# A change to a kernel

A Trainium2 kernel in raw Bass. Each change is traced through the code before it is run; then its result is given, and at the end why.

## The inputs

From the reference program:

~~~python
kernel_name = 'mk_seq_preln_d2_jaxref_r8_a4e663'
~~~

The reference program's inputs, by name, type and shape:

~~~text
L0_attn_x: float32 [4, 512, 512]
L0_attn_attn_qkvw: float32 [512, 1536]
L0_attn_attn_qkvb: float32 [1536]
L0_attn_attn_ow: float32 [512, 512]
L0_attn_attn_ob: float32 [512]
L0_ffn_q_scales: float32 [512, 16]
L0_ffn_q_vals: int32 [512, 16, 32]
L0_ffn_bias: float32 [512]
L1_attn_wq: float32 [512, 512]
L1_attn_wk: float32 [512, 512]
L1_attn_wv: float32 [512, 512]
L1_attn_wo: float32 [512, 512]
L1_ffn_k0: bool [512, 512]
L1_ffn_s0: float32 []
L1_ffn_k1: bool [512, 512]
L1_ffn_s1: float32 []
L1_ffn_k2: bool [512, 512]
L1_ffn_s2: float32 []
~~~

## The kernel

This version passes the check below. Parts that the changes do not touch are left out, as marked.

~~~python
from contextlib import ExitStack
import numpy as np
import concourse.bass as bass
from concourse import mybir
B, T, C = 4, 512, 512
HEADS = 32
HD = C // HEADS
P = 128
KT = C // P
QT = T // P
TILES = B * QT
GROUPS = B * KT
GH = P // HD
QH = 4
PARTS = 3
NEG = -1e30
SCALE = HD ** -0.5
# ... lines 18 to 26 stand in the diff
F32 = mybir.dt.float32
F32R = mybir.dt.float32r
BF16 = mybir.dt.bfloat16
I32 = mybir.dt.int32
U8 = mybir.dt.uint8
AX_X = mybir.AxisListType.X
IDENT, MASK_S, MASK_ST = 0, P, 2 * P
COS, SIN, NSIN = 3 * P, 3 * P + QT, 3 * P + 2 * QT
# ... lines 35 to 50 left out
def wait(eng, sem, value):
    if not (isinstance(value, int) and value <= 0):
        eng.wait_ge(sem, value)
# ... lines 54 to 56 left out
class Memory:
    def __init__(self, nc, ctx, tag, side="left"):
        self.nc, self.ctx, self.tag, self.side, self.sems = nc, ctx, tag, side, []
    def sb(self, name, shape, dt=F32):
        return self.ctx.enter_context(self.nc.sbuf_tensor(f"{self.tag}_{name}", shape, dt, side=self.side))
    def bank(self, name):
        return self.ctx.enter_context(self.nc.psum_tensor(f"{self.tag}_{name}", [P, 512], F32))
    def sem(self, name):
        s = self.ctx.enter_context(self.nc.semaphore(f"{self.tag}_{name}"))
        self.sems.append(s)
        return s
    def clear_sems(self):
        with self.nc.Block() as block:
            @block.sync
            def _(sp):
                for s in self.sems:
                    sp.sem_clear(s)
def three_pass(pe, out, lhs_hi, lhs_lo, rhs_hi, rhs_lo, first, last):
    pe.matmul(out, lhs_hi, rhs_hi, start=first, stop=False)
    pe.matmul(out, lhs_hi, rhs_lo, start=False, stop=False)
    return pe.matmul(out, lhs_lo, rhs_hi, start=False, stop=last)
def over_batches(eng, tile):
    for qt in range(QT):
        tile(0, qt, True, True)
    with eng.Fori(1, B - 1) as b:
        for qt in range(QT):
# ... lines 83 to 94 stand in the diff
    with ExitStack() as ctx:
        m = Memory(nc, ctx, f"pre{layer}")
        if not rope:
            w_raw = m.sb("w_raw", [P, 2, KT, C])
            bias = m.sb("bias", [P, W3])
        eps = m.sb("eps", [P, 1])
# ... lines 101 to 106 left out
        std = m.sb("std", [P, 2, 1])
        rstd = m.sb("rstd", [P, 2, 1])
        qk = m.sb("qk", [P, 2, 2, C])
        turned = m.sb("turned", [P, 2, C])
        rest = m.sb("rest", [P, 2, C])
        parts = m.sb("parts", [P, 2, 2, PARTS, KT, 2 * P], BF16)
        xT_bank = m.bank("xT")
        out_bank = [m.bank(n) for n in ("q", "k", "v")]
        qkT_bank = [m.bank("qT"), m.bank("kT")]
        w_in = [m.sem(f"w_in{i}") for i in range(2)]
        bias_in, x_in = m.sem("bias_in"), m.sem("x_in")
        eps_set, w_hi_done, w_lo_done = m.sem("eps_set"), m.sem("w_hi_done"), m.sem("w_lo_done")
        ln_step, std_done, xn_done = m.sem("ln_step"), m.sem("std_done"), m.sem("xn_done")
        xT_done, xh_done, xl_done = m.sem("xT_done"), m.sem("xh_done"), m.sem("xl_done")
        mm_done = [m.sem(f"mm_{n}") for n in "qkv"]
        turn_done = [m.sem(f"turn_{n}") for n in "qk"]
        ev_done = [m.sem(f"evac_{n}") for n in "qkv"]
        qkT_done = [m.sem(f"{n}T_done") for n in "qk"]
        h_done = [m.sem(f"{n}h_done") for n in "qk"]
# ... lines 126 to 132 stand in the diff
        def vslice(b, kt):
            return V[:, bass.ds(b * (QT * C), QT * C)].rearrange("p (g k c) -> p g k c", g=KT, k=QT)[:, :, kt, :]
        with nc.Block() as block:
            @block.sync
            def _(sp):
                if not rope:
                    def load_x(j):
                        wait(sp, x_in, 16 * j)
# ... lines 141 to 150 stand in the diff
                    sp.dma_start(bias[:, :], io["L0_attn_attn_qkvb"].to_broadcast([P, W3])).then_inc(bias_in, 16)
                    load_weights(2)
                    for j in range(2, TILES):
                        load_x(j)
                with sp.Fori(0, B) as b:
                    for pair in range(2):
                        for n in range(2):
                            sp.wait_ge(l_done[n], 4 * b + 2 * pair + 2)
                            for part in range(PARTS):
                                dst = parts_dram[bass.ds(4 * b, KT), n, part, :, pair * 256:pair * 256 + 256]
# ... lines 161 to 167 stand in the diff
                    act.wait_ge(ln_step, 3 * j + 2)
                    act.activation(std[:, par, :], mean_var[:, par, 1:2], ACT.Sqrt, bias=eps[:, 0:1])\
                       .then_inc(std_done, 1)
# ... lines 171 to 215 stand in the diff
                def ln(j, par):
                    if layer == 0:
                        gated_wait(dve, gate, x_in, 16 * j + 16)
                    dve.bn_stats(stats[:, par, :], xtile(j)).then_inc(ln_step, 1)
# ... lines 220 to 222 left out
                    dve.reciprocal(rstd[:, par, :], std[:, par, :]).then_inc(ln_step, 1)
                    dve.wait_ge(ln_step, 3 * j + 3)
                    wait(dve, xT_done, j - 1)
                    dve.tensor_scalar(xn[:, par, :], xtile(j), mean_var[:, par, 0:1], rstd[:, par, 0:1],
                                      ALU.subtract, ALU.mult).then_inc(xn_done, 1)
# ... lines 228 to 231 left out
                def evacuate(b, kt, n):
                    j = 4 * b + kt
                    par = kt % 2
                    dve.wait_ge(mm_done[n], j + 1)
                    if n == 2:
                        dve.tensor_tensor(vslice(b, kt), out_bank[2][:, :].rearrange("p (g c) -> p g c", g=KT),
                                          bias[:, 2 * C:3 * C].rearrange("p (g c) -> p g c", g=KT), ALU.add)\
                           .then_inc(ev_done[2], 1)
                    elif not rope:
                        dve.tensor_tensor(qk[:, n, par, :], out_bank[n][:, :], bias[:, n * C:(n + 1) * C], ALU.add)\
                           .then_inc(ev_done[n], 1)
                    else:
                        dve.wait_ge(turn_done[n], j + 1)
                        x = out_bank[n][:, :].rearrange("p (i e) -> p e i", e=2)
                        t = turned[:, n, :].rearrange("p (i e) -> p e i", e=2)
                        o = qk[:, n, par, :].rearrange("p (i e) -> p e i", e=2)
                        dve.scalar_tensor_tensor(o[:, 0, :], x[:, 1, :], const[:, NSIN + kt:NSIN + kt + 1],
                                                 t[:, 0, :], ALU.mult, ALU.add)
                        dve.scalar_tensor_tensor(o[:, 1, :], x[:, 0, :], const[:, SIN + kt:SIN + kt + 1],
                                                 t[:, 1, :], ALU.mult, ALU.add).then_inc(ev_done[n], 1)
                def split(b, kt, n):
                    j = 4 * b + kt
                    pair, at = kt // 2, kt % 2 * P
                    piece = rest[:, n, :].rearrange("p (g t) -> p g t", g=KT)
                    dve.wait_ge(h_done[n], j + 1)
                    dve.tensor_tensor(piece, qkT_bank[n][:, :].rearrange("p (g t) -> p g t", g=KT),
                                      parts[:, pair, n, 0, :, at:at + P], ALU.subtract).then_inc(r_done[n], 1)
                    dve.wait_ge(m_done[n], j + 1)
                    dve.tensor_tensor(parts[:, pair, n, 2, :, at:at + P], piece,
                                      parts[:, pair, n, 1, :, at:at + P], ALU.subtract).then_inc(l_done[n], 1)
                def tile(b, kt, next_x, next_ln):
                    j = 4 * b + kt
# ... lines 264 to 290 stand in the diff
                def x_transpose(j, par):
                    pe.wait_ge(xn_done, j + 1)
                    wait(pe, xl_done, j)
                    for k in range(KT):
                        t = pe.transpose(xT_bank[:, k * P:(k + 1) * P], xn[:, par, k * P:(k + 1) * P], ident)
# ... lines 296 to 304 stand in the diff
                    mm.then_inc(mm_done[n], 1)
                def qk_transpose(j, par, n):
                    pe.wait_ge(ev_done[n], j + 1)
                    wait(pe, r_done[n], j)
                    for g in range(KT):
                        t = pe.transpose(qkT_bank[n][:, g * P:(g + 1) * P], qk[:, n, par, g * P:(g + 1) * P], ident)
                    t.then_inc(qkT_done[n], 1)
                def tile(b, kt, next_x, _):
                    j, par = 4 * b + kt, kt % 2
                    first = isinstance(j, int) and j == 0
                    if next_x and not first:
                        x_transpose(j + 1, 1 - par)
                    pe.wait_ge(xl_done, j + 1)
# ... lines 318 to 329 stand in the diff
    pool.wait_ge(step, n + 1)
    pool.tensor_tensor(lo, raw, hi, ALU.subtract).then_inc(step, 1)
    pool.wait_ge(step, n + 2)
def token_tile(heads, b, qt):
    return heads[:, bass.ds(b * (QT * C), QT * C)].rearrange("p (g q c) -> p g q c", g=KT, q=QT)[:, :, qt, :]
class Post0Weights:
    def __init__(self, nc, stack):
        m = Memory(nc, stack, "post0w")
        self.hi = m.sb("w_hi", [P, 2, KT, C], F32R)
        self.lo = m.sb("w_lo", [P, 2, KT, C], F32R)
# ... lines 340 to 342 left out
        self.raw = m.sb("w_raw", [P, 2, KT, C])
# ... lines 344 to 347 left out
    def load(self, sp, io):
        sp.dma_start(self.raw[:, 0, :, :], io["L0_attn_attn_ow"].rearrange("(k p) n -> p k n", p=P)).then_inc(self.w_in[0], 16)
        sp.dma_start(self.codes[:, :, :], io["L0_ffn_q_vals"].rearrange("(k p) n -> p k n", p=P)).then_inc(self.w_in[1], 16)
# ... lines 351 to 355 left out
        for n, name in enumerate(("L0_attn_attn_ob", "L0_ffn_bias")):
            sp.dma_start(self.bias[:, n, :], io[name].to_broadcast([P, C])).then_inc(self.w_in[2], 16)
# ... lines 358 to 374 left out
class Post1Weights:
    def __init__(self, nc, stack):
        m = Memory(nc, stack, "post1w")
        self.hi = m.sb("w_hi", [P, KT, C], F32R)
        self.lo = m.sb("w_lo", [P, KT, C], F32R)
# ... lines 380 to 384 left out
        self.raw = m.sb("w_raw", [P, KT, C])
# ... lines 386 to 388 left out
    def load(self, sp, io):
        sp.dma_start(self.raw[:, :, :], io["L1_attn_wo"].rearrange("(k p) n -> p k n", p=P)).then_inc(self.w_in[0], 16)
        for n in range(3):
            sp.dma_start(self.bits[:, n, :, :], io[f"L1_ffn_k{n}"].rearrange("(k p) n -> p k n", p=P))\
              .then_inc(self.w_in[1], 16)
            sp.dma_start(self.s_in[:, n:n + 1], io[f"L1_ffn_s{n}"].to_broadcast([P, 1])).then_inc(self.w_in[1], 16)
    def prepare(self, pool, part, const):
        if part == 0:
            pool.wait_ge(self.w_in[0], 16)
            split_by_pool(pool, self.hi[:, :, :], self.lo[:, :, :], self.raw[:, :, :], self.step, 0)
            pool.wait_ge(self.w_in[1], 96)
            pool.tensor_scalar(self.s2x[:, :], self.s_in[:, :], 2.0, None, ALU.mult)
        for n in ((), (0,), (1, 2))[part]:
            for k in range(KT):
# ... lines 403 to 409 stand in the diff
    with ExitStack() as stack:
        m = Memory(nc, stack, f"att{layer}", "right")
        q_rows = m.sb("q_rows", [P, 4, QH, T], BF16)
        k_rows = m.sb("k_rows", [P, 4, QH, T], BF16)
        v_group = m.sb("v_group", [P, 2, QT, GH, 2 * HD])
# ... lines 415 to 427 left out
        else:
            s_banks = stack.enter_context(nc.psum_tensor(f"att{layer}_s", [P, QT, 512], F32))
# ... lines 430 to 439 left out
        qk_in = [m.sem(f"qk_in{i}") for i in range(4)]
        s_tile, s_max = m.sem("s_tile"), m.sem("s_max")
        part_step, parts_ready, maxT_done = m.sem("part_step"), m.sem("parts_ready"), m.sem("maxT_done")
        max_copied = m.sem("max_copied")
        max_in = [m.sem(f"max_in{i}") for i in range(2)]
# ... lines 445 to 451 stand in the diff
            return st_bank[slot % ST_BANKS], slot - last
        def loads(t, par):
            return 8 * QK_DMAS * (t - par) + 16 * QK_DMAS
        post.stage(m)
        a_in = m.sem("a_in")
        with nc.Block() as block:
# ... lines 458 to 464 left out
                for t in range(head + 2 * pairs, GROUPS):
                    group(t, t % 2)
            @block.sync
# ... lines 468 to 478 stand in the diff
                        sp.dma_start(q_rows[QK_ROWS + part:QK_ROWS + part + 1, 2 * par + quad, :, :],
                                     max_rows[part * QH:(part + 1) * QH, quad, :]).then_inc(max_in[quad], 16)
                def group(t, par):
                    static = isinstance(t, int)
                    place_max(2 * t + 1, par, 1)
                    if not static or t + 2 < GROUPS:
                        sp.wait_ge(st_tile, 16 * (2 * t + 1))
                        load(t + 2, par, 0)
                    if not static or t + 1 < GROUPS:
                        place_max(2 * t + 2, 1 - par, 0)
                    if not static or t + 2 < GROUPS:
                        sp.wait_ge(st_tile, 16 * (2 * t + 2))
                        load(t + 2, par, 1)
# ... lines 492 to 499 stand in the diff
                    sp.dma_start(post.a_tile[:, qt, :].rearrange("p (g c) -> p g c", g=KT),
                                 token_tile(heads, 0, qt)).then_inc(a_in, 16)
                sp.wait_ge(a_in, 32)
            @block.gpsimd
            def _(pool):
                for par in range(2):
                    pool.memset(v_group[:, par, :, :, :], 1.0).then_inc(ones_set, 1)
                for buf in range(4):
                    pool.wait_ge(ones_set, 2 + buf)
                    pool.memset(k_rows[QK_ROWS:MAX_ROWS, buf, :, :], -1.0).then_inc(ones_set, 1)
# ... lines 510 to 512 left out
                def max_split(v, quad):
                    pool.wait_ge(s_max, 16 * (v + 1))
                    wait(pool, maxT_done, v)
# ... lines 516 to 526 left out
                def group(t, par):
                    wait(pool, pv_done, STEPS * (t - 1))
                    src = heads[:, bass.ds(t * C, C)].rearrange("p (k h d) -> p k h d", k=QT, h=GH)
# ... lines 530 to 543 left out
            def _(dve):
                dve.tensor_copy(identb[:, :], const[:, IDENT:IDENT + P]).then_inc(consts_set, 1)
                dve.tensor_copy(maskb[:, :, :], const[:, MASK_S:MASK_S + 2 * P].rearrange("p (a c) -> p a c", a=2))\
                   .then_inc(consts_set, 1)
                def head_max(v, quad, h):
                    for i in range(0, QT, SPAN):
                        qt = S_ORDER[i]
                        dve.wait_ge(s_tile, 16 * v + 4 * h + with_bank(i))
                        src = s_bank[qt] if causal else s_banks[:, qt:qt + SPAN, :]
                        dve.reduce_max(row_max[:, quad, qt:qt + SPAN, h:h + 1], src, AX_X)\
                           .then_inc(s_max, SPAN)
                def normalize(v, t, quad):
                    dve.wait_ge(oT_done, v + 1)
                    o = t_bank[:, :].rearrange("p (q h d) -> p q h d", q=QT, h=QH)
                    dve.reciprocal(sums[:, :, :], o[:, :, :, HD]).then_inc(sums_done, 1)
# ... lines 559 to 562 left out
                    dve.tensor_tensor(dst, o[:, :, :, 0:HD], inv, ALU.mult).then_inc(ctx_done, 1)
# ... lines 564 to 577 left out
            def _(act):
                def copy_max(v, quad):
                    act.wait_ge(maxT_done, v + 1)
                    act.activation(max_rows[:, quad, :], t_half[0:PARTS * QH, 0:T], ACT.Copy).then_inc(max_copied, 1)
# ... lines 582 to 584 left out
                def group(t, par):
                    first = isinstance(t, int) and t == 0
# ... lines 587 to 606 left out
            def _(pe):
# ... lines 608 to 639 left out
                def max_transpose(v):
                    pe.wait_ge(parts_ready, v + 1)
                    wait(pe, max_copied, v)
                    wait(pe, ctx_done, v - 2)
# ... lines 644 to 647 left out
                def out_transpose(v, maxima):
                    pe.wait_ge(o_copied, v + 1)
                    pe.wait_ge(max_copied, maxima)
                    wait(pe, ctx_done, v)
# ... lines 652 to 655 left out
                def group(t, par):
                    first = isinstance(t, int) and t == 0
                    last = isinstance(t, int) and t + 1 == GROUPS
                    for s in range(STEPS):
                        quad = s // QT
                        if s % QT == 0:
                            if not last:
                                pe.wait_ge(qk_in[2 * (1 - par) + quad], loads(t + 1, 1 - par))
                            pe.wait_ge(max_in[quad], 16 * PARTS * (t + 1))
# ... lines 665 to 683 left out
                for quad in range(2):
                    pe.wait_ge(qk_in[quad], loads(0, 0))
# ... lines 686 to 694 left out
def fetch_outputs(sp, heads, a_tile, b, qt, a_in, aT_done):
    j = QT * b + qt
    wait(sp, aT_done, j - 1)
# ... lines 698 to 701 left out
def low_part(dve, out, bank, high):
    return dve.tensor_tensor(out, bank, high, ALU.subtract)
def post0_phase(nc, io, X, heads, const, weights, qkv):
    w_hi, w_lo, bias, a_tile = weights.hi, weights.lo, weights.bias, weights.a_tile
    with ExitStack() as stack:
        m = Memory(nc, stack, "post0")
        eps = m.sb("eps", [P, 1])
# ... lines 709 to 711 left out
        xT_hi = m.sb("xT_hi", [P, 2, C], F32R)
        xT_lo = m.sb("xT_lo", [P, 2, C], F32R)
        xn = m.sb("xn", [P, 2, C])
        stats = m.sb("stats", [P, 6])
# ... lines 716 to 722 stand in the diff
        eps_set, next_in, next_split = m.sem("eps_set"), m.sem("next_in"), m.sem("next_split")
        a_in = [m.sem(f"a_in{i}") for i in range(2)]
        aT_done, ah_done, al_done = m.sem("aT_done"), m.sem("ah_done"), m.sem("al_done")
        xT_done, xh_done, xl_done = m.sem("xT_done"), m.sem("xh_done"), m.sem("xl_done")
        o_done, f_done = m.sem("o_done"), m.sem("f_done")
        ln_step, std_done, xn_done = m.sem("ln_step"), m.sem("std_done"), m.sem("xn_done")
        o_read, bias_added, x_final = m.sem("o_read"), m.sem("bias_added"), m.sem("x_final")
        def xtile(j):
            return X[:, bass.ds(j * C, C)]
        with nc.Block() as block:
# ... lines 733 to 762 stand in the diff
                def high(out, bank, ready, j, done):
                    act.wait_ge(ready, j + 1)
                    act.activation(out, bank, ACT.Copy).then_inc(done, 1)
                def a_high(j, par):
                    high(aT_hi[:, par, :], aT_bank[:, :], aT_done, j, ah_done)
                def ln_std(j):
                    act.wait_ge(ln_step, 3 * j + 2)
                    act.activation(std[:, :], mean_var[:, 1:2], ACT.Sqrt, bias=eps[:, 0:1]).then_inc(std_done, 1)
                def tile(b, qt, one, two):
                    j, par = QT * b + qt, qt % 2
                    if two:
                        a_high(j + 2, par)
                    high(xT_hi[:, par, :], xT_bank[:, :], xT_done, j, xh_done)
                    if one:
                        ln_std(j + 1)
                a_high(0, 0)
                a_high(1, 1)
                act.wait_ge(eps_set, 1)
                ln_std(0)
                over_batches(act, tile)
            @block.vector
            def _(dve):
                dve.memset(eps[:, :], EPS).then_inc(eps_set, 1)
# ... lines 786 to 788 left out
                def attended(j, par):
                    dve.wait_ge(o_done, j + 1)
                    dve.tensor_tensor(xtile(j), o_bank[par][:, :], xtile(j), ALU.add).then_inc(o_read, 1)
                    gated_wait(dve, gate, o_read, j + 1)
                    dve.bn_stats(stats[:, :], xtile(j)).then_inc(ln_step, 1)
                    gated_wait(dve, gate, ln_step, 3 * j + 1)
                    dve.bn_aggr(mean_var[:, :], stats[:, :]).then_inc(ln_step, 1)
                def normalized(j, par):
                    dve.wait_ge(std_done, j + 1)
                    dve.reciprocal(rstd[:, :], std[:, :]).then_inc(ln_step, 1)
                    dve.wait_ge(ln_step, 3 * j + 3)
                    wait(dve, xT_done, j - 1)
                    dve.tensor_scalar(xn[:, par, :], xtile(j), mean_var[:, 0:1], rstd[:, 0:1],
                                      ALU.subtract, ALU.mult).then_inc(xn_done, 1)
                def final(j, par):
                    dve.wait_ge(bias_added, j + 1)
                    dve.wait_ge(f_done, j + 1)
                    dve.tensor_tensor(xtile(j), f_bank[par][:, :], xtile(j), ALU.add).then_inc(x_final, 1)
# ... lines 807 to 825 left out
            def _(pe):
                ident = const[:, IDENT:IDENT + P]
                def a_transpose(b, qt):
                    wait(pe, al_done, QT * b + qt)
                    wait(pe, a_in[qt % 2], outputs_in(b, qt))
# ... lines 831 to 833 left out
                def x_transpose(j, par):
                    pe.wait_ge(xn_done, j + 1)
                    wait(pe, xl_done, j)
                    for k in range(KT):
                        t = pe.transpose(xT_bank[:, k * P:(k + 1) * P], xn[:, par, k * P:(k + 1) * P], ident)
                    t.then_inc(xT_done, 1)
# ... lines 840 to 844 left out
                def attended(j, par):
                    pe.wait_ge(al_done, j + 1)
                    wait(pe, o_read, j - 1)
                    product(o_bank[par], aT_hi[:, par, :], aT_lo[:, par, :], 0, o_done)
                def dequantized(j, par):
                    pe.wait_ge(xl_done, j + 1)
                    wait(pe, x_final, j - 1)
# ... lines 852 to 867 left out
def post1_phase(nc, X, heads, const, out, weights):
    a_tile, signs, s_in, s2x = weights.a_tile, weights.signs, weights.s_in, weights.s2x
    with ExitStack() as stack:
        m = Memory(nc, stack, "post1", "right")
        eps = m.sb("eps", [P, 1])
# ... lines 873 to 881 left out
        std = m.sb("std", [P, 1])
# ... lines 883 to 893 left out
        h_done, relu_done, hh_done, hl_done = m.sem("h_done"), m.sem("relu_done"), m.sem("hh_done"), m.sem("hl_done")
        x_final, x_out = m.sem("x_final"), m.sem("x_out")
        BANKS = 3 * QT
        def xtile(j):
            return X[:, bass.ds(j * C, C)]
        with nc.Block() as block:
            def over(eng, batch):
                batch(0, True)
                with eng.Fori(1, B - 1) as b:
                    batch(b, True)
                batch(B - 1, False)
            @block.sync
            def _(sp):
                for qt in range(2, QT):
                    fetch_outputs(sp, heads, a_tile, 0, qt, a_in, aT_done)
                def batch(b, more):
# ... lines 910 to 921 stand in the diff
                    act.wait_ge(aT_done, j + 1)
                    act.activation(aT_hi[:, par, :], aT_bank[:, :], ACT.Copy).then_inc(ah_done, 1)
                def ln_std(j):
                    act.wait_ge(ln_step, 3 * j + 2)
                    act.activation(std[:, :], mean_var[:, 1:2], ACT.Sqrt, bias=eps[:, 0:1]).then_inc(std_done, 1)
                def layer_high(b, n, features):
                    for k in features:
                        use = 2 * KT * b + KT * n + k
                        act.wait_ge(h_done, BANKS * b + KT * n + k + 1)
                        wait(act, hl_done, use - KT + 1)
                        act.activation(relu[:, k, :], h_bank[k % 2][:, :], ACT.Relu, scale=s2x[:, n:n + 1])\
                           .then_inc(relu_done, 1)
                        act.wait_ge(relu_done, use + 1)
                        act.activation(act_hi[:, n + 1, k, :], relu[:, k, :], ACT.Copy).then_inc(hh_done, 1)
# ... lines 936 to 941 left out
                def batch(b, more):
                    j = QT * (b + 1)
                    if more:
                        a_high(j, 0)
                    turn_high(b)
                    if more:
                        a_high(j + 1, 1)
                        ln_std(j)
                    layer_high(b, 0, range(KT))
                    if more:
                        a_high(j + 2, 0)
                        ln_std(j + 1)
                    layer_high(b, 1, range(KT // 2))
                    if more:
                        a_high(j + 3, 1)
                        ln_std(j + 2)
                    layer_high(b, 1, range(KT // 2, KT))
                    if more:
                        ln_std(j + 3)
# ... lines 961 to 969 left out
            def _(dve):
                dve.memset(eps[:, :], EPS).then_inc(eps_set, 1)
# ... lines 972 to 974 left out
                def attended(j, par):
                    dve.wait_ge(o_done, j + 1)
                    dve.tensor_tensor(xtile(j), o_bank[par % 2][:, :], xtile(j), ALU.add).then_inc(o_read, 1)
                    gated_wait(dve, gate, o_read, j + 1)
                    dve.bn_stats(stats[:, :], xtile(j)).then_inc(ln_step, 1)
                    gated_wait(dve, gate, ln_step, 3 * j + 1)
                    dve.bn_aggr(mean_var[:, :], stats[:, :]).then_inc(ln_step, 1)
                def normalized(j, par):
                    dve.wait_ge(std_done, j + 1)
                    dve.reciprocal(rstd[:, :], std[:, :]).then_inc(ln_step, 1)
                    dve.wait_ge(ln_step, 3 * j + 3)
                    dve.tensor_scalar(xn[:, par, :], xtile(j), mean_var[:, 0:1], rstd[:, 0:1],
                                      ALU.subtract, ALU.mult).then_inc(xn_done, 1)
# ... lines 988 to 992 left out
                def batch(b, more):
# ... lines 994 to 1032 left out
            def _(pe):
                ident = const[:, IDENT:IDENT + P]
                def a_transpose(b, qt):
                    wait(pe, al_done, QT * b + qt)
                    wait(pe, a_in[qt % 2], outputs_in(b, qt))
# ... lines 1038 to 1040 left out
                def attended(j, par):
                    pe.wait_ge(al_done, j + 1)
                    wait(pe, o_read, j - 1)
# ... lines 1044 to 1048 left out
                def bank_free(b, use):
                    if use < 2:
                        wait(pe, x_final, QT * b - 1 + use)
                    elif use < 2 * KT + 2:
                        pe.wait_ge(relu_done, 2 * KT * b + use - 1)
                    else:
                        pe.wait_ge(x_final, QT * b + use - 2 * KT - 1)
                def layer(b, n, outputs):
                    for o in outputs:
# ... lines 1058 to 1064 left out
                        mm.then_inc(h_done, 1)
                def last_layer(b):
                    for qt in range(QT):
# ... lines 1068 to 1075 left out
                        mm.then_inc(h_done, 1)
                def turn(b):
                    for qt in range(QT):
                        pe.wait_ge(xn_done, QT * b + qt + 1)
                        wait(pe, xl_done, QT * b + qt - 1)
                        for k in range(KT):
                            t = pe.transpose(xT_bank[qt % 2][:, k * P:(k + 1) * P], xn[:, qt, k * P:(k + 1) * P], ident)
                        t.then_inc(xT_done, 1)
                def batch(b, more):
                    j = QT * (b + 1)
                    if more:
                        a_transpose(b + 1, 0)
                    turn(b)
                    if more:
                        attended(j, 0)
                        a_transpose(b + 1, 1)
                    pe.wait_ge(xl_done, QT * b + QT)
                    layer(b, 0, range(KT))
                    if more:
                        attended(j + 1, 1)
                        a_transpose(b + 1, 2)
                    layer(b, 1, range(KT // 2))
                    if more:
                        attended(j + 2, 0)
                        a_transpose(b + 1, 3)
                    layer(b, 1, range(KT // 2, KT))
                    if more:
                        attended(j + 3, 1)
                    last_layer(b)
# ... lines 1105 to 1110 left out
                over(pe, batch)
def build(nc, io, out, phases=6):
    parts_dram = [nc.dram_tensor(f"qk_parts{i}", [GROUPS, 2, PARTS, P, T], BF16, kind="Internal").ap() for i in range(2)]
    with ExitStack() as ctx:
# ... lines 1115 to 1143 stand in the diff
ROWS = ("L0_attn_attn_qkvb", "L0_attn_attn_ob", "L0_ffn_bias", "L1_ffn_s0", "L1_ffn_s1", "L1_ffn_s2")
def lay_out(inputs):
    arrays = {}
    for name, a in inputs.items():
# ... lines 1148 to 1157 left out
def kernel(**inputs):
# ... lines 1159 to 1162 left out
    io = {name: nc.dram_tensor(f"in_{name}", a.shape, mybir.dt.from_np(a.dtype), kind="ExternalInput").ap()
# ... lines 1164 to 1168 left out
~~~

## The check

Each version is built for the chip and then run in the instruction-level simulator with its race detector on. The run must end, and the outputs must be finite and agree with the reference within bounds. A version can fail by a data race, a semaphore race, a deadlock, NaN or inf, wrong values, a read of memory that it has not written, or a refusal by the build. The simulator fills memory that was never written with NaN and refuses most reads of bytes that still belong to an earlier tile. The race detector takes semaphore waits and drains, with what follows from them, as order. Queue order serves between TensorE's matmuls and transposes, except in the row-tile case below; on another engine it does not order a compute instruction's write after an earlier compute instruction's read, whatever the distance. It also counts as data races, when nothing orders them, two engines on one PSUM bank and 32-partition quadrant, reads included; two matmuls from different row tiles of one tiling mode into one bank and quadrant; and two Pool instructions in which different Q7 cores both read or both write the same 16 partitions, the cores being counted from each operand's start partition. A wait on an engine's compute instruction covers its earlier compute instructions. Most reads of SBUF or PSUM bytes last written under another tensor's name are refused, padding included.

## Change 1, to the kernel above

~~~diff
--- before.py
+++ after.py
@@ -18,9 +18,8 @@
 EPS = 1e-5
 EXC = round(C * 0.8)
 INH = 0.8 / (1.0 - 0.8)
-Q_BLOCKS = (0, 1, 2, 0, 1, 0)
-K_BLOCKS = (0, 0, 0, 1, 1, 2)
-QK_ROWS = HD * len(Q_BLOCKS)
+BLOCKS = ((0, 3), (3, 2), (5, 1))
+QK_ROWS = HD * 6
 MAX_ROWS = QK_ROWS + PARTS
 ALU = mybir.AluOpType
 ACT = mybir.ActivationFunctionType
@@ -83,12 +82,14 @@
             tile(b, qt, True, True)
     for qt in range(QT):
         tile(B - 1, qt, qt < QT - 1, qt < QT - 2)
+def before(b, kt):
+    return (b, kt - 1) if kt else (b - 1, QT - 1)
 class QkvWeights:
     def __init__(self, nc, stack, layer, side):
         m = Memory(nc, stack, f"qkv{layer}", side)
         self.hi = m.sb("w_hi", [P, 3, KT, C], F32R)
         self.lo = m.sb("w_lo", [P, 3, KT, C], F32R)
-def pre_phase(nc, layer, io, X, V, parts_dram, const, weights):
+def pre_phase(nc, layer, io, X, V, parts_dram, parts_out, const, weights):
     rope = layer == 1
     W3 = 3 * C
     w_hi, w_lo = weights.hi, weights.lo
@@ -126,7 +127,7 @@
         r_done = [m.sem(f"{n}r_done") for n in "qk"]
         m_done = [m.sem(f"{n}m_done") for n in "qk"]
         l_done = [m.sem(f"{n}l_done") for n in "qk"]
-        parts_out = [m.sem(f"parts_out{n}") for n in range(2)]
+        const_in = m.sem("const_in")
         x_dram = io["L0_attn_x"].rearrange("b (t p) c -> b p t c", p=P)
         def xtile(j):
             return X[:, bass.ds(j * C, C)]
@@ -141,10 +142,11 @@
                         sp.dma_start(xtile(j), x_dram[j // QT][:, j % QT, :]).then_inc(x_in, 16)
                     def load_weights(n):
                         if n == 2:
-                            sp.wait_ge(w_lo_done, 1)
+                            sp.wait_ge(w_lo_done, KT)
                         sp.dma_start(w_raw[:, n % 2, :, :], w_dram[:, :, n * C:(n + 1) * C]).then_inc(w_in[n % 2], 16)
                     w_dram = io["L0_attn_attn_qkvw"].rearrange("(k p) n -> p k n", p=P)
                     load_x(0)
+                    sp.dma_start(const[:, :], io["consts"]).then_inc(const_in, 16)
                     load_weights(0)
                     load_weights(1)
                     load_x(1)
@@ -161,7 +163,7 @@
                                 sp.dma_start(dst.rearrange("g p t -> p g t"), parts[:, pair, n, part, :, :])\
                                   .then_inc(parts_out[pair], 16)
                 for pair in range(2):
-                    sp.wait_ge(parts_out[pair], B * 96)
+                    sp.wait_ge(parts_out[pair], (B - 1) * 96)
             @block.scalar
             def _(act):
                 def ln_std(j, par):
@@ -171,45 +173,54 @@
                 def x_high(j, par):
                     act.wait_ge(xT_done, j + 1)
                     act.activation(xT_hi[:, par, :], xT_bank[:, :], ACT.Copy).then_inc(xh_done, 1)
+                def turn(j, kt, n):
+                    if rope:
+                        act.wait_ge(mm_done[n], j + 1)
+                        act.activation(turned[:, n, :], out_bank[n][:, :], ACT.Copy,
+                                       scale=const[:, COS + kt:COS + kt + 1]).then_inc(turn_done[n], 1)
+                def split(b, kt, n):
+                    j = 4 * b + kt
+                    pair, at = kt // 2, kt % 2 * P
+                    act.wait_ge(qkT_done[n], j + 1)
+                    if kt % 2 == 0:
+                        wait(act, parts_out[pair], 96 * b)
+                    act.activation(parts[:, pair, n, 0, :, at:at + P],
+                                   qkT_bank[n][:, :].rearrange("p (g t) -> p g t", g=KT), ACT.Copy)\
+                       .then_inc(h_done[n], 1)
+                    act.wait_ge(r_done[n], j + 1)
+                    act.activation(parts[:, pair, n, 1, :, at:at + P],
+                                   rest[:, n, :].rearrange("p (g t) -> p g t", g=KT), ACT.Copy)\
+                       .then_inc(m_done[n], 1)
                 def tile(b, kt, xt, ln):
                     j = 4 * b + kt
                     if xt:
                         x_high(j + 1, (kt + 1) % 2)
-                    if rope:
-                        for n in range(2):
-                            act.wait_ge(mm_done[n], j + 1)
-                            act.activation(turned[:, n, :], out_bank[n][:, :], ACT.Copy,
-                                           scale=const[:, COS + kt:COS + kt + 1]).then_inc(turn_done[n], 1)
+                    turn(j, kt, 0)
+                    if not (isinstance(j, int) and j == 0):
+                        split(*before(b, kt), 1)
+                    turn(j, kt, 1)
                     if ln:
                         ln_std(j + 2, kt % 2)
                     if rope:
                         act.wait_ge(mm_done[2], j + 1)
                         act.activation(vslice(b, kt), out_bank[2][:, :].rearrange("p (g c) -> p g c", g=KT), ACT.Copy)\
                            .then_inc(ev_done[2], 1)
-                    pair, at = kt // 2, kt % 2 * P
-                    for n in range(2):
-                        act.wait_ge(qkT_done[n], j + 1)
-                        if kt % 2 == 0:
-                            wait(act, parts_out[pair], 96 * b)
-                        act.activation(parts[:, pair, n, 0, :, at:at + P],
-                                       qkT_bank[n][:, :].rearrange("p (g t) -> p g t", g=KT), ACT.Copy)\
-                           .then_inc(h_done[n], 1)
-                        act.wait_ge(r_done[n], j + 1)
-                        act.activation(parts[:, pair, n, 1, :, at:at + P],
-                                       rest[:, n, :].rearrange("p (g t) -> p g t", g=KT), ACT.Copy)\
-                           .then_inc(m_done[n], 1)
+                    split(b, kt, 0)
                 act.wait_ge(eps_set, 1)
+                act.activation(std[:, 1, :], eps[:, :], ACT.Sqrt)
                 ln_std(0, 0)
                 x_high(0, 0)
                 if not rope:
                     for n in range(3):
                         act.wait_ge(w_in[n % 2], 16 * (n // 2 + 1))
-                        act.activation(w_hi[:, n, :, :], w_raw[:, n % 2, :, :], ACT.Copy).then_inc(w_hi_done, 1)
+                        for k in range(KT):
+                            act.activation(w_hi[:, n, k, :], w_raw[:, n % 2, k, :], ACT.Copy).then_inc(w_hi_done, 1)
                         if n == 1:
                             ln_std(1, 1)
                 else:
                     ln_std(1, 1)
                 over_batches(act, tile)
+                split(B - 1, QT - 1, 1)
             @block.vector
             def _(dve):
                 dve.memset(eps[:, :], EPS).then_inc(eps_set, 1)
@@ -264,27 +275,31 @@
                     if next_x:
                         x_low(j + 1, (kt + 1) % 2)
                     evacuate(b, kt, 0)
+                    if not (isinstance(j, int) and j == 0):
+                        split(*before(b, kt), 1)
                     evacuate(b, kt, 1)
                     if next_ln:
                         ln(j + 2, kt % 2)
                     if not rope:
                         evacuate(b, kt, 2)
                     split(b, kt, 0)
-                    split(b, kt, 1)
                 ln(0, 0)
                 x_low(0, 0)
                 if not rope:
                     for n in range(3):
-                        dve.wait_ge(w_hi_done, n + 1)
-                        dve.tensor_tensor(w_lo[:, n, :, :], w_raw[:, n % 2, :, :], w_hi[:, n, :, :], ALU.subtract)\
-                           .then_inc(w_lo_done, 1)
+                        for k in range(KT):
+                            dve.wait_ge(w_hi_done, KT * n + k + 1)
+                            dve.tensor_tensor(w_lo[:, n, k, :], w_raw[:, n % 2, k, :], w_hi[:, n, k, :], ALU.subtract)\
+                               .then_inc(w_lo_done, 1)
                         if n == 1:
                             ln(1, 1)
                 else:
                     ln(1, 1)
                 if not rope:
+                    dve.wait_ge(const_in, 16)
                     dve.wait_ge(bias_in, 16)
                 over_batches(dve, tile)
+                split(B - 1, QT - 1, 1)
             @block.tensor
             def _(pe):
                 ident = const[:, IDENT:IDENT + P]
@@ -296,9 +311,9 @@
                     t.then_inc(xT_done, 1)
                 def project(j, par, n):
                     wait(pe, ev_done[n], j)
-                    if not rope and isinstance(j, int) and j == 0:
-                        pe.wait_ge(w_lo_done, n + 1)
                     for k in range(KT):
+                        if not rope and isinstance(j, int) and j == 0:
+                            pe.wait_ge(w_lo_done, KT * n + k + 1)
                         mm = three_pass(pe, out_bank[n][:, :], xT_hi[:, par, k * P:(k + 1) * P],
                                         xT_lo[:, par, k * P:(k + 1) * P], w_hi[:, n, k, :],
                                         w_lo[:, n, k, :], k == 0, k == KT - 1)
@@ -318,12 +333,16 @@
                     project(j, par, 0)
                     if first:
                         x_transpose(1, 1)
+                    if not first:
+                        qk_transpose(j - 1, 1 - par, 1)
                     project(j, par, 1)
+                    project(j, par, 2)
                     qk_transpose(j, par, 0)
-                    project(j, par, 2)
-                    qk_transpose(j, par, 1)
+                if not rope:
+                    pe.wait_ge(const_in, 16)
                 x_transpose(0, 0)
                 over_batches(pe, tile)
+                qk_transpose(TILES - 1, (TILES - 1) % 2, 1)
         m.clear_sems()
 def split_by_pool(pool, hi, lo, raw, step, n):
     pool.tensor_scalar(hi, raw, 1.0, None, ALU.mult).then_inc(step, 1)
@@ -403,7 +422,7 @@
                 mul = const[:, SGN_MUL + k:SGN_MUL + k + 1] if n else 2.0
                 add = const[:, SGN_ADD + k:SGN_ADD + k + 1] if n else -1.0
                 pool.tensor_scalar(self.signs[:, n, k, :], self.bits[:, n, k, :], mul, add, ALU.mult, ALU.add)
-def attention_phase(nc, layer, io, X, heads, parts_dram, const, post):
+def attention_phase(nc, layer, io, X, heads, parts_dram, parts_out, const, post):
     causal = layer == 1
     STEPS = 2 * QT
     SPAN = 1 if causal else 2
@@ -445,7 +464,7 @@
         st_tile, exp_done, pv_done = m.sem("st_tile"), m.sem("exp_done"), m.sem("pv_done")
         v_ready, o_copied, oT_done = m.sem("v_ready"), m.sem("o_copied"), m.sem("oT_done")
         sums_done, ctx_done = m.sem("sums_done"), m.sem("ctx_done")
-        QK_DMAS = 2 * len(Q_BLOCKS)
+        QK_DMAS = 12
         def st_use(s, h):
             slot = 4 * (s % 2) + h
             last = max(i for i in range(slot - 8, slot) if i % 8 % ST_BANKS == slot % ST_BANKS)
@@ -468,11 +487,12 @@
             def _(sp):
                 def load(t, par, quad):
                     buf = 2 * par + quad
-                    for rows, n, blocks in ((q_rows, 0, Q_BLOCKS), (k_rows, 1, K_BLOCKS)):
-                        for i, part in enumerate(blocks):
-                            src = parts_dram[bass.ds(t, 1), n, part, quad * 64:quad * 64 + 64, :]
-                            sp.dma_start(rows[i * HD:(i + 1) * HD, buf, :, :],
-                                         src.rearrange("o (h d) t -> d (o h) t", d=HD)).then_inc(qk_in[buf], 16)
+                    for k_part, (at, count) in enumerate(BLOCKS):
+                        for rows, n in ((q_rows, 0), (k_rows, 1)):
+                            for i in range(count):
+                                src = parts_dram[bass.ds(t, 1), n, k_part if n else i, quad * 64:quad * 64 + 64, :]
+                                sp.dma_start(rows[(at + i) * HD:(at + i + 1) * HD, buf, :, :],
+                                             src.rearrange("o (h d) t -> d (o h) t", d=HD)).then_inc(qk_in[buf], 16)
                 def place_max(v, par, quad):
                     sp.wait_ge(max_copied, v + 1)
                     for part in range(PARTS):
@@ -492,8 +512,10 @@
                 for t in range(2):
                     for quad in range(2):
                         load(t, t, quad)
+                for pair in range(2):
+                    sp.wait_ge(parts_out[pair], B * 96)
+                place_max(0, 0, 0)
                 post.load(sp, io)
-                place_max(0, 0, 0)
                 over_groups(sp, group, 1, 3)
                 sp.wait_ge(ctx_done, 2 * KT)
                 for qt in range(2):
@@ -716,7 +738,7 @@
         mean_var = m.sb("mean_var", [P, 2])
         std = m.sb("std", [P, 1])
         rstd = m.sb("rstd", [P, 1])
-        next_raw = m.sb("next_raw", [P, KT, C])
+        next_raw = m.sb("next_raw", [P, 2, KT, C])
         aT_bank, xT_bank = m.bank("aT"), m.bank("xT")
         o_bank = [m.bank(f"o{i}") for i in range(2)]
         f_bank = [m.bank(f"f{i}") for i in range(2)]
@@ -733,30 +755,35 @@
             @block.sync
             def _(sp):
                 def load_next(n):
-                    wait(sp, next_split, 2 * n)
+                    wait(sp, next_split, 2 * n - 2)
                     name = ("L1_attn_wq", "L1_attn_wk", "L1_attn_wv")[n]
-                    sp.dma_start(next_raw[:, :, :], io[name].rearrange("(k p) n -> p k n", p=P)).then_inc(next_in, 16)
+                    sp.dma_start(next_raw[:, n % 2, :, :], io[name].rearrange("(k p) n -> p k n", p=P)).then_inc(next_in, 16)
                 def tile(b, qt, one, two):
                     if two:
                         fetch_outputs(sp, heads, a_tile, b + (qt + 2) // QT, (qt + 2) % QT, a_in, aT_done)
-                    if isinstance(b, int) and b == 0 and qt % 2 == 0:
-                        load_next(qt // 2)
                     if isinstance(b, int) and b == B - 1 and qt == 0:
                         load_next(2)
+                load_next(0)
+                load_next(1)
                 over_batches(sp, tile)
             @block.gpsimd
             def _(pool):
-                def split_next(n):
+                def next_high(n):
                     pool.wait_ge(next_in, 16 * (n + 1))
-                    split_by_pool(pool, qkv.hi[:, n, :, :], qkv.lo[:, n, :, :], next_raw[:, :, :], next_split, 2 * n)
+                    pool.tensor_scalar(qkv.hi[:, n, :, :], next_raw[:, n % 2, :, :], 1.0, None, ALU.mult)\
+                        .then_inc(next_split, 1)
+                def next_low(n):
+                    pool.wait_ge(next_split, 2 * n + 1)
+                    pool.tensor_tensor(qkv.lo[:, n, :, :], next_raw[:, n % 2, :, :], qkv.hi[:, n, :, :], ALU.subtract)\
+                        .then_inc(next_split, 1)
                 def tile(b, qt, one, two):
                     j = QT * b + qt
                     pool.wait_ge(xn_done, j + 1)
                     pool.tensor_tensor(xtile(j), xtile(j), bias[:, 1, :], ALU.add).then_inc(bias_added, 1)
-                    if isinstance(b, int) and b == 0 and qt in (1, 3):
-                        split_next(qt // 2)
-                    if isinstance(b, int) and b == B - 1 and qt == 1:
-                        split_next(2)
+                    if isinstance(b, int) and b == 0 and qt > 0:
+                        (None, next_high, next_low, next_high)[qt](qt // 2 if qt < 3 else 1)
+                    if isinstance(b, int) and b == B - 1 and qt < 3:
+                        (next_low, next_high, next_low)[qt]((1, 2, 2)[qt])
                 over_batches(pool, tile)
             @block.scalar
             def _(act):
@@ -910,12 +937,16 @@
                     if more:
                         for qt in range(QT):
                             fetch_outputs(sp, heads, a_tile, b + 1, qt, a_in, aT_done)
+                over(sp, batch)
+            @block.gpsimd
+            def _(pool):
+                def batch(b, more):
                     for qt in range(QT):
-                        sp.wait_ge(x_final, QT * b + qt + 1)
-                        sp.dma_start(out[bass.ds(b, 1), qt * P:(qt + 1) * P, :].rearrange("o p c -> (o p) c"),
-                                     xtile(QT * b + qt)).then_inc(x_out, 16)
-                over(sp, batch)
-                sp.wait_ge(x_out, 16 * TILES)
+                        pool.wait_ge(x_final, QT * b + qt + 1)
+                        pool.dma_start(out[bass.ds(b, 1), qt * P:(qt + 1) * P, :].rearrange("o p c -> (o p) c"),
+                                       xtile(QT * b + qt)).then_inc(x_out, 16)
+                over(pool, batch)
+                pool.wait_ge(x_out, 16 * TILES)
             @block.scalar
             def _(act):
                 def a_high(j, par):
@@ -1115,29 +1146,24 @@
         m = Memory(nc, ctx, "main")
         X = m.sb("x", [P, TILES * C])
         const = m.sb("const", [P, CONSTS])
-        const_in = m.sem("const_in")
-        with nc.Block() as block:
-            @block.sync
-            def _(sp):
-                sp.dma_start(const[:, :], io["consts"]).then_inc(const_in, 16)
-                sp.wait_ge(const_in, 16)
+        parts_out = [[m.sem(f"parts_out{i}{n}") for n in range(2)] for i in range(2)]
         heads = m.sb("heads", [P, TILES * C])
         with ExitStack() as stack:
-            pre_phase(nc, 0, io, X, heads, parts_dram[0], const, QkvWeights(nc, stack, 0, "right"))
+            pre_phase(nc, 0, io, X, heads, parts_dram[0], parts_out[0], const, QkvWeights(nc, stack, 0, "right"))
         with ExitStack() as qkv_stack:
             with ExitStack() as stack:
                 post = Post0Weights(nc, stack)
                 if phases > 1:
-                    attention_phase(nc, 0, io, X, heads, parts_dram[0], const, post)
+                    attention_phase(nc, 0, io, X, heads, parts_dram[0], parts_out[0], const, post)
                 qkv = QkvWeights(nc, qkv_stack, 1, "right")
                 if phases > 2:
                     post0_phase(nc, io, X, heads, const, post, qkv)
             if phases > 3:
-                pre_phase(nc, 1, io, X, heads, parts_dram[1], const, qkv)
+                pre_phase(nc, 1, io, X, heads, parts_dram[1], parts_out[1], const, qkv)
         with ExitStack() as stack:
             post = Post1Weights(nc, stack)
             if phases > 4:
-                attention_phase(nc, 1, io, X, heads, parts_dram[1], const, post)
+                attention_phase(nc, 1, io, X, heads, parts_dram[1], parts_out[1], const, post)
             if phases > 5:
                 post1_phase(nc, X, heads, const, out, post)
 TURNED = ("L0_ffn_q_scales", "L0_ffn_q_vals", "L1_attn_wq", "L1_attn_wk", "L1_attn_wv")
~~~

### Trace

1. Hunks in order.
 - Constants: `BLOCKS` replaces the two block tuples, and `QK_ROWS` becomes HD * 6.
 - `before(b, kt)` is added, and `pre_phase` takes `parts_out`.
 - `const_in` moves into pre. The const DMA goes on the sync queue after `load_x(0)`.
 - `load_weights(2)` waits for `w_lo_done` KT.
 - The final pre wait drops to (B-1)*96.
 - ACT, DVE and PE delay the k split and k transpose by one tile. Weight splits go by k, and a warm-up Sqrt writes `std[:, 1, :]`.
 - Attention loads are reordered. The B*96 wait and `place_max(0,0,0)` come before `post.load`.
 - post0: `next_raw` gets two slots, and `load_next`, `next_high` and `next_low` are re-timed.
 - post1: output DMAs move to gpsimd.
 - build: four `parts_out` semaphores live in main.

2. `BLOCKS`. (0,3) gives q parts 0,1,2 with k part 0 in blocks 0-2. (3,2) gives q 0,1 with k 1 in blocks 3-4. (5,1) gives q 0 with k 2 in block 5. This equals the old tuples. There are 3*2+2*2+1*2 = 12 DMAs, equal to `QK_DMAS = 12`, and 96 rows.

3. const. Pre 0 reads it as `ident` on PE, behind `pe.wait_ge(const_in, 16)`. The ACT and DVE reads of COS/SIN are rope only. Later phases follow the Block end after two engines have waited.

4. Weights. `w_lo_done` reaches 4 once all k of n=0 are split, so `load_weights(2)` overwrites slot 0 only after that. PE waits for KT*n+k+1, at most 12 of 12. ACT's third `w_in[0]` wait is 32, which comes after DVE's first four increments, with no cycle.

5. Warm-up Sqrt. It is an ACT write of `std[:, 1, :]`, rewritten by `ln_std(1, 1)`. Is the pair ordered? `ln_std(1,1)` waits for `ln_step` 5. DVE reaches 5 only after waiting for `std_done` 1, whose increment is later on ACT than the warm-up. Ordered. `eps` is covered by `eps_set`.

6. Delayed k path, middle tile j=5.
 - PE: project q(5), transpose k(4) behind `ev_done[1]` 5 and `r_done[1]` 4, project k, project v, transpose q(5).
 - ACT: turn 0, split k(4), turn 1, `ln_std(7)`, v, split q(5).
 - DVE: evacuate 0, split k(4), evacuate 1, `ln(7)`, then split q(5).
 - Each wait names work placed earlier in this interleaving, so no cycle appears.

7. Reuse in that path. `qk[:, 1, par]` at tile j was read by transpose k(j-2). DVE's split k(j-2), in tile j-1, waited on `h_done`, which follows `qkT_done`. `rest[:, 1]` rewritten by split k(j) follows `h_done` ← `qkT_done` ← `ev_done[1]` j+1, and evacuate k(j) sits after split k(j-1) on DVE. The first tile skips split k(-1). The tail runs tile 15 with par 1, and `l_done[1]` reaches 16.

8. `parts_out`. Can the 288 wait be met by batch 3's DMAs? Those issue only after `l_done`, which follows ACT's `wait(act, parts_out[pair], 96 * b)` at b=3. At that point 18 DMAs had been issued, exactly 288. Batches 0-2 have therefore landed. The attention loads before the B*96 wait are t=0,1, both batch 0.

9. The last `parts` DMAs outlive the phase. `q_rows` and `k_rows` are first on the right side, while `parts` is on the left. `post.load` follows the B*96 wait, and `exp` needs `max_in`, which also follows it. The full attention allocation and the pool lines that place `prepare` are left out. Whether `place_max` before `post.load` matters to the pool cannot be read.

10. post0 loads. `load_next(0)` waits for -2 and `load_next(1)` for 0, so neither waits. Both issue back to back and each adds 16 to the one `next_in`. `next_high(0)` waits for 16. The Trainium skill says two DMAs in flight on one semaphore can satisfy the first count before the first has landed. The read of `next_raw[:, 0]` may be exposed to load 1's early increments. This is a possible semaphore race.

11. post0 pool calls, by hand. Batch 0 uses `(None, next_high, next_low, next_high)[qt](qt // 2 if qt < 3 else 1)`.
 - qt=1: `next_high(0)`. `next_in` ≥ 16, then `next_split` = 1.
 - qt=2: the argument is 2 // 2 = 1, so the call is `next_low(1)`, not `next_low(0)`. It runs `pool.wait_ge(next_split, 2 * n + 1)`, a wait for 3.
 - Who raises `next_split` from 1 to 3? Only `next_high` and `next_low`, both on pool behind this wait. The semaphore stays at 1.

12. Could anything else release it? The sync engine only waits on `next_split` (`load_next(2)`, 2). The printed post0 code has no other incrementer, and the replaced `split_next` used the same semaphore from pool. Even the whole call list is high 0, low 1, high 1, then low 1, high 2, low 2, so low 0 never appears. Pool stops in tile 2 of batch 0. `bias_added` stays at 3, DVE's `final(3)` needs 4, and the rest stall.

13. post1. The gpsimd DMAs read X behind `x_final` and write `out` in HBM. `x_out` is awaited at 256 in total. A legal queue, and nothing wrong there.

14. Weighing. The shared `next_in` is a possible race. The wait for 3 on a semaphore at 1, whose only incrementer is the waiting engine, holds on every schedule. Forecast: the run hangs in post0 on pool, with a semaphore race report on `next_in` as the lesser alternative.

Verdict before the run: it deadlocks (chance of passing: 2 in 100).

### Result

The version deadlocked.

~~~text
DeadlockException: Deadlock detected!
simulate(): machine quiescent with 9 timeline(s) still parked — deadlock:
  Core 0: PL waits for an instruction of its own.
  The program has branches, so an instruction said to be still to come may never run.
  Core 0: PL is stuck at I-4329 (TensorTensor, kernel.py:777): post0_next_split (Sem166) is 1 and must be >= 3. PL I-4329 (TensorTensor, kernel.py:777) would add 1, but PL is stuck at it; 4 more instructions would add to it.
  Core 0: DVE is stuck at I-4647 (EventSemaphore, just before kernel.py:833): post0_bias_added (Sem181) is 3 and must be >= 4. PL I-4331 (TensorTensor, kernel.py:782) would add 1, but comes 1 instruction after I-4329, where PL is stuck; 8 more instructions would add to it.
  Core 0: SP is stuck at I-11729 (FusedRegOps, just before kernel.py:720): post0_aT_done (Sem169) is 8 and must be >= 9. PE I-5033 (Matmult, kernel.py:859) adds 1 on each pass of its loop, and PE is stuck in that loop at I-5105; 5 more instructions would add to it.
  Core 0: PE is stuck at I-5105 (EventSemaphore, just before kernel.py:74): post0_al_done (Sem171) is 7 and must be >= 8. DVE I-4636 (TensorTensor, kernel.py:725) adds 1 on each pass of its loop, and DVE is stuck in that loop at I-4647; 5 more instructions 
~~~

## Trying a fix

Step 11 has it: at `qt == 2` the index `qt // 2` gives 1, so PL waits at I-4329 for `next_split` 3 with 1 reached. `qt // 3` supplies 0, 0, 1. Step 10's `next_in` sharing is given one semaphore per slot as well.

~~~diff
--- before.py
+++ after.py
@@ -743,5 +743,6 @@
         o_bank = [m.bank(f"o{i}") for i in range(2)]
         f_bank = [m.bank(f"f{i}") for i in range(2)]
-        eps_set, next_in, next_split = m.sem("eps_set"), m.sem("next_in"), m.sem("next_split")
+        eps_set, next_split = m.sem("eps_set"), m.sem("next_split")
+        next_in = [m.sem(f"next_in{i}") for i in range(2)]
         a_in = [m.sem(f"a_in{i}") for i in range(2)]
         aT_done, ah_done, al_done = m.sem("aT_done"), m.sem("ah_done"), m.sem("al_done")
@@ -758,5 +759,6 @@
                     wait(sp, next_split, 2 * n - 2)
                     name = ("L1_attn_wq", "L1_attn_wk", "L1_attn_wv")[n]
-                    sp.dma_start(next_raw[:, n % 2, :, :], io[name].rearrange("(k p) n -> p k n", p=P)).then_inc(next_in, 16)
+                    sp.dma_start(next_raw[:, n % 2, :, :], io[name].rearrange("(k p) n -> p k n", p=P))\
+                      .then_inc(next_in[n % 2], 16)
                 def tile(b, qt, one, two):
                     if two:
@@ -770,5 +772,5 @@
             def _(pool):
                 def next_high(n):
-                    pool.wait_ge(next_in, 16 * (n + 1))
+                    pool.wait_ge(next_in[n % 2], 16 * (n // 2 + 1))
                     pool.tensor_scalar(qkv.hi[:, n, :, :], next_raw[:, n % 2, :, :], 1.0, None, ALU.mult)\
                         .then_inc(next_split, 1)
@@ -782,5 +784,5 @@
                     pool.tensor_tensor(xtile(j), xtile(j), bias[:, 1, :], ALU.add).then_inc(bias_added, 1)
                     if isinstance(b, int) and b == 0 and qt > 0:
-                        (None, next_high, next_low, next_high)[qt](qt // 2 if qt < 3 else 1)
+                        (None, next_high, next_low, next_high)[qt](qt // 3)
                     if isinstance(b, int) and b == B - 1 and qt < 3:
                         (next_low, next_high, next_low)[qt]((1, 2, 2)[qt])
~~~

The calls become high 0, low 0, high 1, low 1, high 2, low 2, so the waits for 1, 3 and 5 are met. Load 2 waits for `next_split` 2, hence after slot 0's first count was consumed, and slot counts reach 32 and 16. One semaphore is added. The second layer and the gpsimd output DMAs have not yet run to the end, which is the remaining risk. Chance of passing: 86 in 100.

The patched version passed the check.

The patched version passed, which bears out the repaired index and the call order given with the patch; it was not run on a chip. The patch cures the hang and keeps both loads in flight, at the price of one more semaphore. The printed part of the deadlock message names no race on `next_in`: no need for the `next_in` lines is shown.

## Why change 1 failed

The deciding rule, from the code and the message, is that an engine cannot pass a wait whose missing increments all come from the waiting instruction itself or from behind it on the same queue. A chip would hang too (not run), since the count can never be met.

Before the change, `split_next` handed one `n` to `split_by_pool`, so both halves and their waits used the same index. `load_next(n)` waited for `2 * n`, which kept a single load in flight on `next_in`.

The trace in hindsight. The forecast of the trace was right. Step 11 decided it by evaluating `qt // 2` at `qt` 2, and step 12 by finding no other incrementer and listing all six calls; its `bias_added` of 3 against 4 agrees with the message.

Step 5 rests on the left-out DVE wait for `std_done`. Step 9 rests on left-out attention lines, and its "`exp` needs `max_in`" is printed only as PE's wait for `max_in`; the `exp` lines are left out.

Step 10's suspicion, two loads in flight on `next_in`, was not reported in the failing run. The patched version gives each slot a semaphore of its own, so its pass tells nothing about the shared one. By the code, load 1's increments are ordered neither after the wait for 16 nor after load 0's increments; but pool reaches that wait only behind `xn_done` 2, which follows PE's wait for `a_in[0]` 16, the count of a sync DMA issued behind both loads. Step 4 miscounts a detail: the wait for 32 is ACT's third wait on `w_in` but its second on `w_in[0]`; its conclusion does not depend on that.

To carry over. When a change splits a helper into two halves chosen by a table and an argument expression, write out every resulting call with its argument, and check each wait value against the increments that can be made without passing it, above all when the waiting engine is the only incrementer.
